# A change to a kernel

A Trainium2 kernel in raw Bass. Each change is traced through the code before it is run; then its result is given, and at the end why.

## The inputs

The reference program's inputs, by name, type and shape:

~~~text
x: float32 [2, 1024, 256]
ctx_1024: float32 [2, 154, 256]
mask_Bx1xSxS2_ik1: int32 [2, 1, 1024, 154]
L0_attn_Wq: float32 [16, 256, 64]
L0_attn_Wk: float32 [16, 256, 64]
L0_attn_Wv: float32 [16, 256, 64]
L0_attn_bq: float32 [16, 64]
L0_attn_bk: float32 [16, 64]
L0_attn_bv: float32 [16, 64]
L0_attn_Wo: float32 [1024, 256]
L0_attn_bo: float32 [256]
L0_xattn_W_out: float32 [256, 256]
L0_xattn_b_out: float32 [256]
L0_ffn_shared_w1: float32 [256, 1024]
L0_ffn_shared_b1: float32 [1024]
L0_ffn_shared_w2: float32 [1024, 256]
L0_ffn_shared_b2: float32 [256]
L0_ffn_router_w: float32 [256, 8]
L0_ffn_router_b: float32 [8]
L0_ffn_exp_w1: float32 [8, 256, 1024]
L0_ffn_exp_b1: float32 [8, 1024]
L0_ffn_exp_w2: float32 [8, 1024, 256]
L0_ffn_exp_b2: float32 [8, 256]
~~~

## The kernel

This version passes the check below. Parts that the changes do not touch are left out, as marked.

~~~python
# ... lines 1 to 4 stand in the diff
F32 = mybir.dt.float32
F32R = mybir.dt.float32r
BF16 = mybir.dt.bfloat16
I32 = mybir.dt.int32
U32 = mybir.dt.uint32
ALU = mybir.AluOpType
ACT = mybir.ActivationFunctionType
AX = mybir.AxisListType
ds = bass.ds
P = 128
EPS = 1e-5
MASKED = -1e30
FREE = 1
FREE_H = 2
CROSS_MASKED = -1e20
class Chain:
    def __init__(self, eng, sem):
        self.eng, self.sem, self.base, self.k, self.turn, self.per = eng, sem, 0, 0, 0, 0
    def loop(self, turn, per):
        self.base += self.k
        self.turn, self.per, self.k = turn, per, 0
    def end(self, turns):
        assert self.k == self.per, (self.k, self.per)
        self.base += turns * self.per
        self.turn, self.per, self.k = 0, 0, 0
# ... lines 30 to 33 left out
def decoder_layer(nc, x, ctx, mask, wq, wk, wv, bq, bk, bv, wo, bo, w_out, b_out,
                  sw1, sb1, sw2, sb2, rw, rb, ew1, eb1, ew2, eb2, out):
    NB, S, D = x.shape
    H, _, DH = wq.shape
    K2 = ctx.shape[1]
    F = sw1.shape[1]
    NE = rw.shape[1]
    T = NB * S
    NT = T // P
    TB = S // P
    C = D // P
    NP = H // 2
    HD = H * DH
    J = HD // P
    FJ = F // P
# ... lines 49 to 53 left out
    BLK = 256
# ... lines 55 to 58 left out
    with ExitStack() as stack:
        def sb(name, shape, dt=F32):
            return stack.enter_context(nc.sbuf_tensor(name, shape, dt))
        def sem(name):
            return stack.enter_context(nc.semaphore(name))
        x_sb = sb("x_sb", [P, NT, D])
        xT_hi = sb("xT_hi", [P, C, T], F32R)
        xT_lo = sb("xT_lo", [P, C, T], F32R)
        wo_sb = sb("wo_sb", [P, J, D])
        ctx_diag = sb("ctx_diag", [P, NB, C, HC, K2])
        v_main = sb("v_main", [P, NB, H, V1])
        v_rest = sb("v_rest", [P, NB, H, V1])
        w_outT = sb("w_outT", [P, C, D])
        rw_sb = sb("rw_sb", [P, C, NE])
        ident = sb("ident", [P, P])
# ... lines 74 to 79 stand in the diff
        rb_b = sb("rb_b", [P, NE])
        b1T = sb("b1T", [P, (NE + 1) * FJ])
        mean_var = sb("mean_var", [P, NT, 2])
# ... lines 83 to 85 left out
        logits = sb("logits", [P, NT, NE])
        weight = sb("weight", [P, 2, NT])
        dest = sb("dest", [P, 2, NT], U32)
# ... lines 89 to 96 stand in the diff
            a = arena[:, place[0]:place[0] + words]
            place[0] += words
            assert place[0] <= arena.shape[1], place[0]
            if dt is not F32:
                a = a.bitcast(dt)
            names = "abcd"[:len(shape)]
            if len(shape) > 1:
                a = a.rearrange(f"p ({' '.join(names)}) -> p {' '.join(names)}",
                                **{n: s for n, s in zip(names, shape)})
            return a
        place_r = [0]
        def region_r(*shape):
            words = int(np.prod(shape))
            a = arena_r[:, place_r[0]:place_r[0] + words]
            place_r[0] += words
            assert place_r[0] <= arena_r.shape[1], place_r[0]
            names = "abcd"[:len(shape)]
            if len(shape) > 1:
                a = a.rearrange(f"p ({' '.join(names)}) -> p {' '.join(names)}",
                                **{n: s for n, s in zip(names, shape)})
# ... lines 117 to 127 stand in the diff
        wout_in = region(C, D)
        place[0] -= NB * 2 * D + 2 * P + C * D
        prob = [region(S) for _ in range(2)]
        probT = [region(TB, P) for _ in range(2)]
        neg_max = region(2)
# ... lines 133 to 138 stand in the diff
        o_tile = [region(HD) for _ in range(2)]
        oT = [region(J, P) for _ in range(2)]
        xn2 = [region(D) for _ in range(2)]
        xn2T = [region(C, P) for _ in range(2)]
        mask_in = [region(K2, dt=I32) for _ in range(2)]
        mask_add = [region(K2 // 2, dt=BF16) for _ in range(2)]
        energy = [region(UH, K2) for _ in range(2)]
# ... lines 146 to 174 left out
        hot1, hot2, eq, cand, masked, shifted, expd, both, pos, picked, jm8, pos2 = [
            route[:, i] for i in range(12)]
# ... lines 177 to 190 left out
        o_dram = nc.dram_tensor("attention_out", [T, HD], F32, kind="Internal").ap()
        x3_dram = nc.dram_tensor("x3", [T, D], F32, kind="Internal").ap()
        ys = nc.dram_tensor("y_sorted", [MAX_BLOCKS * BLK, D], F32, kind="Internal").ap()
        sc = stack.enter_context(nc.psum_tensor("sc", [P, 4 * 512], F32))
        tp = [stack.enter_context(nc.psum_tensor(f"tp{i}", [P, 512], F32)) for i in range(2)]
        acc = [stack.enter_context(nc.psum_tensor(f"acc{i}", [P, 512], F32)) for i in range(2)]
        def pair(name):
            return [sem(name + "_even"), sem(name + "_odd")]
        pool_step, vector_step = sem("pool_step"), sem("vector_step")
        x_in, small_in, w_in, rows_in, rest_in, zeros_ready, xs_zero = [sem(n) for n in (
            "x_in", "small_in", "w_in", "rows_in", "rest_in", "zeros_ready", "xs_zero")]
        consts_ready, prep_turned, prep_copied = sem("consts_ready"), sem("prep_turned"), sem("prep_copied")
        stats_done, rstd_done = sem("stats_done"), sem("rstd_done")
        xn_ready, xn_turned, xT_hi_ready, xT_ready = [pair(n) for n in (
# ... lines 205 to 212 stand in the diff
        o_staged, mask_staged, mask_ready = pair("o_staged"), pair("mask_staged"), pair("mask_ready")
        o_turned, o_turned_dve, o_turned_act, y_done = [pair(n) for n in (
            "o_turned", "o_turned_dve", "o_turned_act", "y_done")]
        var_done, rstd2_done = pair("var_done"), pair("rstd2_done")
        xn2_ready, xn2_turned, xn2_taken = [pair(n) for n in ("xn2_ready", "xn2_turned", "xn2_taken")]
        energy_done, shifted_done, cexp_done, p_turned, pm_taken, pr_taken, cpv_done = [pair(n) for n in (
            "energy_done", "shifted_done", "cexp_done", "p_turned", "pm_taken", "pr_taken", "cpv_done")]
        o2_ready, o2_turned, o2_taken, y2_done, x3_stored, logits_done, logits_taken = [pair(n) for n in (
            "o2_ready", "o2_turned", "o2_taken", "y2_done", "x3_stored", "logits_done", "logits_taken")]
        gap_ready, route_exp_done, both_ready, counted, experts_ready, dest_ready, scattered = [sem(n) for n in (
            "gap_ready", "route_exp_done", "both_ready", "counted", "experts_ready", "dest_ready", "scattered")]
        o_free, x3_free = sem("o_free"), pair("x3_free")
        b2_in, w1_in, w2_in, xb_in = [sem(n) for n in ("b2_in", "w1_in", "w2_in", "xb_in")]
        w1_hi_ready, w1_ready, w2_hi_ready, w2_ready = [sem(n) for n in (
            "w1_hi_ready", "w1_ready", "w2_hi_ready", "w2_ready")]
        xb_turned, xb_hi_ready, xb_ready = [sem(n) for n in ("xb_turned", "xb_hi_ready", "xb_ready")]
        h_done, gelu_done, h_ready, ffn_done, ffn_taken = [sem(n) for n in (
            "h_done", "gelu_done", "h_ready", "ffn_done", "ffn_taken")]
        yb_taken, y_stored, gathered, final_done, out_stored = (
            sem("yb_taken"), sem("y_stored"), pair("gathered"), sem("final_done"), sem("out_stored"))
        xf = x.rearrange("b (t p) d -> p (b t) d", p=P)
        of = out.rearrange("b (t p) d -> p (b t) d", p=P)
# ... lines 235 to 244 stand in the diff
            sp.dma_start(x_sb[:, 0:NT // 2, :], xf[:, 0:NT // 2, :]).then_inc(x_in, 16)
            sp.dma_start(x_sb[:, NT // 2:NT, :], xf[:, NT // 2:NT, :]).then_inc(x_in, 16)
            for b in range(NB):
                sp.dma_start(ctx_in[:, b, 0, :], ctx[b, 0:P, :]).then_inc(small_in, 16)
                sp.dma_start(ctx_in[0:KR, b, 1, :], ctx[b, P:K2, :]).then_inc(small_in, 16)
            for k, w in enumerate((bq, bk, bv)):
                sp.dma_start(bias_in[k * NP:(k + 1) * NP, :], w.rearrange("(p h) d -> p (h d)", h=2)).then_inc(small_in, 16)
# ... lines 252 to 265 stand in the diff
                with sp.Fori(0, TB // 2) as j:
                    jj = b * (TB // 2) + j
                    for u in range(2):
                        sp.wait_ge(o_turned[u], jj + FREE)
                        sp.dma_start(o_tile[u], o_dram[ds((jj * 2 + u) * P, P), :]).then_inc(o_staged[u], 16)
                        sp.wait_ge(mask_ready[u], jj + FREE)
                        sp.dma_start(mask_in[u], mask[ds(b, 1), 0, ds((j * 2 + u) * P, P), :]
                                     .rearrange("a p k -> (a p) k")).then_inc(mask_staged[u], 16)
            for u in range(2):
                sp.wait_ge(logits_taken[u], NT // 2 + FREE)
# ... lines 276 to 282 left out
            with sp.Fori(0, MAX_BLOCKS) as n:
                e = sp.value_load(block_expert[0:1, ds(n, 1)], min_val=0, max_val=NE - 1)
                sp.wait_ge(w1_ready, n * 2 + 2)
                sp.dma_start(w1_raw, ew1[ds(e, 1)].rearrange("a (c p) f -> p (a c) f", p=P)).then_inc(w1_in, 16)
                sp.wait_ge(scattered, 16 * 2 * NT)
                sp.wait_ge(xb_turned, n + FREE)
                sp.dma_start(xb, xs[ds(n * BLK, BLK), :].rearrange("(t p) d -> p t d", p=P)).then_inc(xb_in, 16)
                sp.wait_ge(w2_ready, n * 4 + 4)
                sp.dma_start(w2_raw, ew2[ds(e, 1)].rearrange("a (c p) f -> p (a c) f", p=P)).then_inc(w2_in, 16)
            with sp.Fori(0, NT) as t:
                sp.wait_ge(final_done, t + 1)
                sp.dma_start(of[:, ds(t, 1), :], x_sb[:, ds(t, 1), :]).then_inc(out_stored, 16)
            sp.wait_ge(out_stored, 16 * NT)
# ... lines 296 to 303 stand in the diff
            step(pool.tensor_copy(identb[:], ident[:]))
            step(pool.memset(causal[:], 0.0))
            step(pool.affine_select(out=causal[:], in_=causal[:], compare_op=ALU.is_ge, fill=MASKED, base=0,
# ... lines 307 to 309 left out
                                    pattern=[[1, P]], channel_multiplier=-1))
            step(pool.affine_select(out=head_of[:], in_=ones[:, 0:HC], compare_op=ALU.is_ge, fill=0.0, base=0,
                                    pattern=[[-CD, HC]], channel_multiplier=1))
# ... lines 313 to 320 stand in the diff
            for r in range(UH):
                step(pool.memset(v_rest[r * RS:r * RS + KR, :, r::UH, CD:V1], 1.0))
            step(pool.iota(jm8, [[0, NT], [1, NE]], base=-NE, channel_multiplier=0,
# ... lines 324 to 337 left out
                pool.dma_start(dst[:], src.partition_broadcast(P)).then_inc(rows_in, 16)
            pool.wait_ge(stats_done, 1)
            step(pool.tensor_scalar(rstd[:], mean_var[:, :, 1], EPS, None, ALU.add))
# ... lines 341 to 356 stand in the diff
            pool.sem_inc(zeros_ready, 1)
            with pool.Fori(0, NT // 2) as j:
# ... lines 359 to 362 left out
                for u in range(2):
                    pool.wait_ge(xn2_ready[u], j * 2 + 2)
                    pool.dma_start(x3_dram[ds((j * 2 + u) * P, P), :], xn2[u]).then_inc(x3_stored[u], 16)
                for u in range(2):
                    pool.wait_ge(x3_stored[u], j * 16 + 16)
                    pool.sem_inc(x3_free[u], 1)
            def w2_low(idx):
                for q in range(4):
                    pool.wait_ge(w2_hi_ready, idx * 4 + q + 1)
                    at = slice(q * FJ // 4, (q + 1) * FJ // 4)
# ... lines 373 to 384 left out
            pool.wait_ge(y_stored, 16 * MAX_BLOCKS + 16 * FREE)
# ... lines 386 to 390 left out
                                            bass.IndirectOffsetOnAxis(ap=dest[:, k, t:t + 1], axis=0)
                                            ).then_inc(gathered[t % 2], 16)
# ... lines 393 to 399 stand in the diff
            for t in range(NT):
                st = v.bn_stats(stats[:, t, :], x_sb[:, t, :])
# ... lines 402 to 407 left out
            for b in range(NB):
                for c in range(C):
                    for h in range(HC):
                        v.tensor_scalar(ctx_diag[:, b, c, h, :], sc[:, b * 512 + c * K2:b * 512 + (c + 1) * K2],
# ... lines 412 to 418 stand in the diff
                return v.tensor_tensor(xT_lo[:, :, at], tp[u][:, 0:D].rearrange("p (c t) -> p c t", c=C),
                                       xT_hi[:, :, at].bitcast(F32), ALU.subtract)
            v.wait_ge(rstd_done, 1)
            with v.Fori(0, NT // 2) as j:
                for u in range(2):
                    t = j * 2 + u
                    v.wait_ge(xn_turned[u], j + FREE)
                    v.tensor_scalar(xn[u], x_sb[:, ds(t, 1), :].rearrange("p a d -> p (a d)"),
                                    mean_var[:, ds(t, 1), 0], rstd[:, ds(t, 1)],
                                    ALU.subtract, ALU.mult).then_inc(xn_ready[u], 1)
# ... lines 429 to 471 stand in the diff
                step(v.tensor_tensor(x_tile(t), add, x_tile(t), ALU.add))
                step(v.scalar_tensor_tensor(x_tile(t), x_tile(t), 1.0, row, ALU.mult, ALU.add, accum_out=ln_sum[u]))
                step(v.tensor_scalar(ln_sum[u], ln_sum[u], -1.0 / D, None, ALU.mult))
                step(v.tensor_scalar(xn2[u], x_tile(t), ln_sum[u], None, ALU.add))
                step(v.tensor_tensor_reduce(ln_sq[u], xn2[u], xn2[u], 1.0, 0.0, ALU.mult, ALU.add, ln_var[u]))
                v.tensor_scalar(ln_var[u], ln_var[u], 1.0 / D, EPS, ALU.mult, ALU.add).then_inc(var_done[u], 1)
            def normalize(u, ln, jj):
                v.wait_ge(rstd2_done[u], jj * 2 + ln)
                v.tensor_scalar(xn2[u], xn2[u], ln_r[u], None, ALU.mult).then_inc(xn2_ready[u], 1)
            v.wait_ge(rows_in, 64)
            with v.Fori(0, NT // 2) as jj:
                step.loop(jj, 2 * (5 + NQ + 1 + 5))
                for u in range(2):
                    v.wait_ge(mask_staged[u], jj * 16 + 16)
                    v.wait_ge(energy_done[u], jj * NQ + FREE)
                    v.tensor_scalar(mask_add[u], mask_in[u], 0.0, CROSS_MASKED, ALU.is_equal, ALU.mult
                                    ).then_inc(mask_ready[u], 1)
                for u in range(2):
                    v.wait_ge(o_turned[u], jj + 1 + FREE)
                    v.tensor_copy(oT[u][:, 0:4, :].rearrange("p a b -> p (a b)"), sc[:, u * 1024:u * 1024 + 512]
                                  ).then_inc(o_turned_dve[u], 1)
                for u in range(2):
                    v.wait_ge(y_done[u], jj + 1)
                    v.wait_ge(x3_free[u], jj + FREE)
# ... lines 496 to 583 left out
            def hidden_parts(m):
                for k in range(FJ // 2):
                    at = slice(2 * k, 2 * k + 2)
# ... lines 587 to 592 left out
            def w1_low(idx):
                for q in range(2):
                    v.wait_ge(w1_hi_ready, idx * 2 + q + 1)
                    at = slice(q * F // 2, (q + 1) * F // 2)
# ... lines 597 to 613 left out
            def expert_block(n, last):
# ... lines 615 to 618 left out
                v.wait_ge(ffn_done, n + (NSH + 1 + FREE))
                v.wait_ge(y_stored, n * 16 + 16 * FREE)
# ... lines 621 to 624 left out
                v.sem_inc(ffn_taken, 1)
# ... lines 626 to 637 left out
            for t in range(NT):
                v.wait_ge(gathered[t % 2], (t // 2 + 1) * 32)
                step(v.scalar_tensor_tensor(x_sb[:, t, :], y_got[0][:, t % 2, :], weight[:, 0, t:t + 1],
                                            x_sb[:, t, :], ALU.mult, ALU.add))
                v.scalar_tensor_tensor(x_sb[:, t, :], y_got[1][:, t % 2, :], weight[:, 1, t:t + 1],
                                       x_sb[:, t, :], ALU.mult, ALU.add).then_inc(final_done, 1)
# ... lines 644 to 683 stand in the diff
                    act.wait_ge(o_turned[u], jj + 1 + FREE)
                    act.activation(oT[u][:, 4:8, :].rearrange("p a b -> p (a b)"), sc[:, u * 1024 + 512:(u + 1) * 1024],
                                   ACT.Copy).then_inc(o_turned_act[u], 1)
                def take_xn2(ln):
                    for u in range(2):
                        act.wait_ge(xn2_turned[u], jj * 2 + ln)
                        turned_rows = tp[u][:, 0:D].rearrange("p (c t) -> p c t", c=C)
# ... lines 691 to 703 left out
                for k in range(2 * NQ):
                    u, q = k % 2, k // 2
                    act.wait_ge(p_turned[u], jj * NQ + q + 1)
                    act.activation(pmT[u].rearrange("p a b -> p (a b)"), tp[u][:], ACT.Copy).then_inc(pm_taken[u], 1)
# ... lines 708 to 717 left out
            def w1_high(idx):
                act.wait_ge(w1_in, idx * 16 + 16)
                for q in range(2):
                    at = slice(q * F // 2, (q + 1) * F // 2)
                    act.activation(w1_hi[:, :, at], w1_raw[:, :, at], ACT.Copy).then_inc(w1_hi_ready, 1)
            def w2_high(q):
                at = slice(q * FJ // 4, (q + 1) * FJ // 4)
                act.activation(w2_hi[:, at, :], w2_raw[:, at, :], ACT.Copy).then_inc(w2_hi_ready, 1)
            def hidden(m, first_bias, w2_idx):
                for k in range(FJ // 2):
                    act.wait_ge(h_done, m * (FJ // 2) + k + 1)
                    act.wait_ge(h_ready, m * (FJ // 2) + k + FREE_H - 1)
                    for i in range(2):
                        y = act.activation(h_raw[k % 2][:, i, :], sc[:, k * 512 + i * BLK:k * 512 + (i + 1) * BLK], ACT.Gelu,
                                           bias=b1T[:, ds(first_bias + 2 * k + i, 1)])
# ... lines 733 to 737 left out
            def next_block(n):
                act.wait_ge(xb_turned, n + 1 + FREE)
                act.activation(xb_hi.rearrange("p a b -> p (a b)"), tp[0][:], ACT.Copy).then_inc(xb_hi_ready, 1)
                w1_high(n + 1)
            def expert_block(n, last):
# ... lines 743 to 747 left out
                act.dma_start(ys[ds(n * BLK, BLK), :].rearrange("(t p) d -> p t d", p=P), yb).then_inc(y_stored, 16)
# ... lines 749 to 757 left out
            with act.Fori(0, MAX_BLOCKS - 1) as n:
                expert_block(n, False)
# ... lines 760 to 766 stand in the diff
            for b in range(NB):
                for c in range(C):
                    at = b * 512 + c * K2
                    pe.transpose(sc[:, at:at + P], ctx_in[:, b, 0, c * P:(c + 1) * P], ident[:])
                    pe.transpose(sc[:, at + P:at + K2], ctx_in[0:KR, b, 1, c * P:(c + 1) * P], ident[0:KR, 0:KR])
            for ci in range(C):
# ... lines 773 to 777 left out
            pe.transpose(sc[:, 1536 + P:1536 + P + nb1], b1_in[0:nb1, :], ident[0:nb1, 0:nb1]).then_inc(prep_turned, 1)
            with pe.Fori(0, NT // 2) as j:
                for u in range(2):
                    pe.wait_ge(xn_ready[u], j + 1)
                    pe.wait_ge(xT_ready[u], j + FREE)
                    for c in range(C):
                        tr = pe.transpose(tp[u][:, c * P:(c + 1) * P], xn[u][:, c * P:(c + 1) * P], ident[:])
                    tr.then_inc(xn_turned[u], 1)
# ... lines 786 to 848 stand in the diff
            with pe.Fori(0, NB) as b:
                with pe.Fori(0, TB // 2) as j:
                    jj = b * (TB // 2) + j
                    for u in range(2):
                        pe.wait_ge(o_staged[u], jj * 16 + 16)
                        for r in range(J):
                            tr = pe.transpose(sc[:, u * 1024 + r * P:u * 1024 + (r + 1) * P],
                                              o_tile[u][:, r * P:(r + 1) * P], ident[:])
                        tr.then_inc(o_turned[u], 1)
                    for u in range(2):
                        pe.wait_ge(o_turned_dve[u], jj + 1)
                        pe.wait_ge(o_turned_act[u], jj + 1)
                        pe.wait_ge(logits_taken[u], jj + FREE)
                        for r in range(J):
                            mm = pe.matmul(acc[u][:, 0:D], oT[u][:, r, :], wo_sb[:, r, :], start=(r == 0), stop=(r == J - 1))
                        mm.then_inc(y_done[u], 1)
                    def turn_xn2(ln):
                        for u in range(2):
                            pe.wait_ge(xn2_ready[u], jj * 2 + ln)
                            for c in range(C):
                                tr = pe.transpose(tp[u][:, c * P:(c + 1) * P], xn2[u][:, c * P:(c + 1) * P], ident[:])
                            tr.then_inc(xn2_turned[u], 1)
                    turn_xn2(1)
                    def energies(k):
# ... lines 873 to 877 left out
                        for a in range(2):
# ... lines 879 to 882 left out
                            mm = pe.matmul(bank.rearrange("p (h k) -> p h k", h=2), identb[:],
# ... lines 884 to 887 left out
                    for k in range(2 * NQ):
# ... lines 889 to 898 left out
                        at = q * UH * V1
# ... lines 900 to 902 left out
                        for r in range(UH):
                            mm = pe.matmul(acc[u][:, at + r * V1:at + (r + 1) * V1], pmT[u][:, r, :],
# ... lines 905 to 907 left out
                    for u in range(2):
                        pe.wait_ge(o2_ready[u], jj + 1)
                        for c in range(C):
                            tr = pe.transpose(tp[u][:, c * P:(c + 1) * P], o2[u][:, c * P:(c + 1) * P], ident[:])
                        tr.then_inc(o2_turned[u], 1)
                    for u in range(2):
                        pe.wait_ge(o2_taken[u], jj + 1)
                        for c in range(C):
                            mm = pe.matmul(acc[u][:, 0:D], o2T[u][:, c, :], w_outT[:, c, :], start=(c == 0), stop=(c == C - 1))
                        mm.then_inc(y2_done[u], 1)
                    turn_xn2(2)
                    for u in range(2):
                        pe.wait_ge(xn2_taken[u], jj * 2 + 2)
                        for c in range(C):
                            mm = pe.matmul(acc[u][:, 0:NE], xn2T[u][:, c, :], rw_sb[:, c, :], start=(c == 0), stop=(c == C - 1))
# ... lines 923 to 927 left out
            def ffn_in(idx, x_hi, x_lo):
                for k in range(FJ):
                    if k % 4 == 0:
                        pe.wait_ge(w1_ready, idx * 2 + k // 4 + 1)
                    at = slice(k * P, (k + 1) * P)
                    terms = [(w, x, c) for w, x in ((w1_hi, x_hi), (w1_lo, x_hi), (w1_hi, x_lo)) for c in range(C)]
                    for i, (w, x, c) in enumerate(terms):
                        mm = pe.matmul(sc[:, k * BLK:(k + 1) * BLK], w[:, c, at], x(c),
# ... lines 936 to 938 left out
            def ffn_out(m, idx):
                pe.wait_ge(ffn_taken, m + FREE)
                for k in range(FJ):
# ... lines 942 to 944 left out
                    for tt in range(TT):
                        rows = slice(tt * P, (tt + 1) * P)
                        for i, (h, w) in enumerate(((h_hi, w2_hi), (h_hi, w2_lo), (h_lo, w2_hi))):
                            mm = pe.matmul(acc[tt][:, 0:D], h[:, k, rows], w[:, k, :],
# ... lines 949 to 995 left out
~~~

## The check

Each version is built for the chip and then run in the instruction-level simulator with its race detector on. The run must end, and the outputs must be finite and agree with the reference within bounds. A version can fail by a data race, a semaphore race, a deadlock, NaN or inf, wrong values, a read of memory that it has not written, or a refusal by the build. The simulator fills memory that was never written with NaN and refuses most reads of bytes that still belong to an earlier tile. The race detector takes semaphore waits and drains, with what follows from them, as order. Queue order serves between TensorE's matmuls and transposes, except in the row-tile case below; on another engine it does not order a compute instruction's write after an earlier compute instruction's read, whatever the distance. It also counts as data races, when nothing orders them, two engines on one PSUM bank and 32-partition quadrant, reads included; two matmuls from different row tiles of one tiling mode into one bank and quadrant; and two Pool instructions in which different Q7 cores both read or both write the same 16 partitions, the cores being counted from each operand's start partition. A wait on an engine's compute instruction covers its earlier compute instructions. Most reads of SBUF or PSUM bytes last written under another tensor's name are refused, padding included.

## Change 1, to the kernel above

~~~diff
--- before.py
+++ after.py
@@ -1,4 +1,4 @@
-from contextlib import ExitStack
+from contextlib import ExitStack, contextmanager
 import numpy as np
 import concourse.bass as bass
 from concourse import mybir
@@ -74,6 +74,7 @@
         identb = sb("identb", [P, P], BF16)
         causal = sb("causal", [P, P], BF16)
         bias_qkv = sb("bias_qkv", [P, 3, NP])
+        bias_now = sb("bias_now", [P, 3])
         bo_b = sb("bo_b", [P, D])
         bout_b = sb("bout_b", [P, D])
         sb2_b = sb("sb2_b", [P, D])
@@ -89,8 +90,8 @@
         block_expert = sb("block_expert", [P, MAX_BLOCKS], I32)
         zero_rows = sb("zero_rows", [P, D])
         head_of = sb("head_of", [P, HC])
-        arena = sb("arena", [P, 12800])
-        arena_r = sb("arena_r", [P, 13312], F32R)
+        arena = sb("arena", [P, 12288])
+        arena_r = sb("arena_r", [P, 13824], F32R)
         place = [0]
         def region(*shape, dt=F32):
             words = int(np.prod(shape))
@@ -117,11 +118,9 @@
             return a
         xn = [region(D) for _ in range(2)]
         w_pair = region(3, C, P)
-        q_pad = [region(S) for _ in range(2)]
-        kT = region(S)
-        o_turn = region(TB, P)
-        vT = region(S)
-        v_pair = region(TB, P)
+        fresh = [region(S // 2) for _ in range(2)]
+        o_turn = [region(TB, P) for _ in range(2)]
+        v_pair = [region(TB, P) for _ in range(2)]
         ctx_in = region(NB, 2, D)
         bias_in = region(P)
         b1_in = region(P)
@@ -133,6 +132,10 @@
         row_sum = region(2 * TB)
         row_inv = region(2 * TB)
         w_pair_hi, w_pair_lo = region_r(3, C, P), region_r(3, C, P)
+        q_hi = [[region_r(S) for _ in range(2)] for _ in range(2)]
+        q_lo = [[region_r(S) for _ in range(2)] for _ in range(2)]
+        k_hi = [region_r(S) for _ in range(2)]
+        k_lo = [region_r(S) for _ in range(2)]
         place[0] = 0
         UH = 4
         NQ = H // UH
@@ -205,8 +208,8 @@
             "xn_ready", "xn_turned", "xT_hi_ready", "xT_ready")]
         w_hi_ready, w_lo_ready = sem("w_hi_ready"), sem("w_lo_ready")
         o_stored, x3_loaded = sem("o_stored"), sem("x3_loaded")
-        w_pair_in, proj_done, q_taken, k_taken, v_taken = [sem(n) for n in (
-            "w_pair_in", "proj_done", "q_taken", "k_taken", "v_taken")]
+        w_pair_in, proj_done, fresh_ready, hi_ready, lo_ready, v_turned, v_taken = [sem(n) for n in (
+            "w_pair_in", "proj_done", "fresh_ready", "hi_ready", "lo_ready", "v_turned", "v_taken")]
         turned, turned_taken = pair("turned"), pair("turned_taken")
         scores_done, max_done, exp_done, pv_done, o_taken = [sem(n) for n in (
             "scores_done", "max_done", "exp_done", "pv_done", "o_taken")]
@@ -235,10 +238,20 @@
         STEPS = 2 * TB
         TURNS = NB * NP
         chunks = [[(s % 2, 0, s // 2 + 1)] if s // 2 < 4 else [(0, 0, 4), (1, 4, s // 2 - 3)] for s in range(STEPS)]
-        fills = [[1 + sum(cb == k for r in range(s + 1) for cb, _, _ in chunks[r]) for k in range(2)]
+        fills = [[sum(cb == k for r in range(s + 1) for cb, _, _ in chunks[r]) for k in range(2)]
                  for s in range(STEPS)]
         FILLS = fills[-1][0]
-        assert fills[-1] == [FILLS, FILLS]
+        assert fills[-1] == [FILLS, FILLS] and NB == 2
+        SLOTS = [("q", 0, 0), ("q", 1, 1), ("k", 0, 2), ("k", 1, 3), ("v", 0, 4), ("turn", 0, 0), ("v", 1, 5), ("turn", 1, 1)]
+        UNITS, QK, HALVES = 6, 4, 2
+        SPLIT_AT = len(SLOTS)
+        HS = S // 2
+        def attention(turn, loop):
+            with loop(0, NP - 1) as p:
+                turn(p, 0, True, True)
+                turn(p, 1, True, True)
+            turn(NP - 1, 0, True, False)
+            turn(NP - 1, 1, False, False)
         block = stack.enter_context(nc.Block())
         @block.sync
         def _(sp):
@@ -252,14 +265,16 @@
             sp.dma_start(b1_in[0:NE * FJ, :], eb1.rearrange("e (j p) -> (e j) p", p=P)).then_inc(small_in, 16)
             sp.dma_start(b1_in[NE * FJ:(NE + 1) * FJ, :], sb1.rearrange("(j p) -> j p", p=P)).then_inc(small_in, 16)
             sp.dma_start(wout_in, w_out.rearrange("(c p) d -> p c d", p=P)).then_inc(small_in, 16)
-            with sp.Fori(0, NB) as b:
-                with sp.Fori(0, NP) as p:
-                    sp.wait_ge(w_lo_ready, b * NP + p + FREE)
-                    for k, w in enumerate((wq, wk, wv)):
-                        for c in range(C):
-                            sp.dma_start(w_pair[:, k, c, :].rearrange("e (h d) -> e h d", h=2),
-                                         w[ds(2 * p, 2), c * P:(c + 1) * P, :].rearrange("h e d -> e h d")
-                                         ).then_inc(w_pair_in, 16)
+            def load_pair(p):
+                for k, w in enumerate((wq, wk, wv)):
+                    for c in range(C):
+                        sp.dma_start(w_pair[:, k, c, :].rearrange("e (h d) -> e h d", h=2),
+                                     w[ds(2 * p, 2), c * P:(c + 1) * P, :].rearrange("h e d -> e h d")
+                                     ).then_inc(w_pair_in, 16)
+            load_pair(0)
+            with sp.Fori(0, NP - 1) as p:
+                sp.wait_ge(w_lo_ready, p + 1)
+                load_pair(p + 1)
             sp.wait_ge(o_taken, TURNS * STEPS + FREE)
             sp.wait_ge(o_stored, TURNS * TB * 16)
             with sp.Fori(0, NB) as b:
@@ -296,8 +311,9 @@
         @block.gpsimd
         def _(pool):
             step = Chain(pool, pool_step)
-            for signal in (w_lo_ready, o_free, *x3_free):
+            for signal in x3_free:
                 pool.sem_inc(signal, FREE)
+            pool.sem_inc(o_free, FREE_H)
             step(pool.memset(ident[:], 0.0))
             step(pool.affine_select(out=ident[:], in_=ident[:], compare_op=ALU.not_equal, fill=1.0, base=0,
                                     pattern=[[-1, P]], channel_multiplier=1))
@@ -313,8 +329,6 @@
             step(pool.affine_select(out=head_of[:], in_=head_of[:], compare_op=ALU.is_ge, fill=0.0, base=CD - 1,
                                     pattern=[[CD, HC]], channel_multiplier=-1))
             step(pool.memset(power[:], -0.5))
-            step(pool.memset(q_pad[0][DH:P, :], 0.0))
-            step(pool.memset(q_pad[1][0:DH, :], 0.0))
             step(pool.memset(v_rest[:], 0.0))
             step(pool.memset(v_main[:], 1.0))
             step(pool.memset(tile_base[:, 0, :], 0.0))
@@ -341,16 +355,47 @@
             pool.tensor_tensor(rstd[:], rstd[:], power[:], ALU.pow).then_inc(rstd_done, 1)
             for n in range(MAX_BLOCKS * TT):
                 pool.dma_start(xs[n * P:(n + 1) * P, :], zero_rows[:]).then_inc(xs_zero, 16)
-            with pool.Fori(0, NB) as b:
-                with pool.Fori(0, NP) as p:
-                    it = b * NP + p
-                    pool.wait_ge(w_hi_ready, it + 1)
-                    pool.tensor_tensor(w_pair_lo, w_pair, w_pair_hi.bitcast(F32), ALU.subtract).then_inc(w_lo_ready, 1)
-                    for i in range(TB):
-                        pool.wait_ge(o_taken, it * STEPS + 2 * i + 2 + FREE)
-                        pool.dma_start(o_dram[ds(b * S + i * P, P), ds(p * P, P)], o_turn[:, i, :]).then_inc(o_stored, 16)
-                    pool.wait_ge(o_stored, (it + 1) * (TB * 16))
-                    pool.sem_inc(o_free, 1)
+            def weights_low(p):
+                pool.wait_ge(w_hi_ready, p + 1)
+                pool.tensor_tensor(w_pair_lo, w_pair, w_pair_hi.bitcast(F32), ALU.subtract).then_inc(w_lo_ready, 1)
+            def low_parts(t, b, slot):
+                what, half, k = SLOTS[slot]
+                at = slice(half * HS, (half + 1) * HS)
+                if what in "qk":
+                    if not isinstance(t, int) or t * QK + k > 0:
+                        pool.wait_ge(lo_ready, t * QK + k)
+                    pool.wait_ge(hi_ready, t * QK + k + 1)
+                if what == "q":
+                    for h in range(2):
+                        rows = slice(h * DH, (h + 1) * DH)
+                        i = pool.tensor_tensor(q_lo[b][h][rows, at], fresh[k % 2][rows, :], q_hi[b][h][rows, at].bitcast(F32),
+                                               ALU.subtract)
+                    i.then_inc(lo_ready, 1)
+                if what == "k":
+                    pool.tensor_tensor(k_lo[b][:, at], fresh[k % 2], k_hi[b][:, at].bitcast(F32), ALU.subtract
+                                       ).then_inc(lo_ready, 1)
+            def turn(p, b, next_turn, next_pair):
+                it = p * NB + b
+                for s in range(STEPS):
+                    if next_turn and s == 0:
+                        pool.wait_ge(w_lo_ready, p + b + 1)
+                    if next_turn and s < len(SLOTS):
+                        low_parts(it + 1, 1 - b, s)
+                    if s == SPLIT_AT and next_pair and b == 0:
+                        pool.wait_ge(lo_ready, (it + 2) * QK)
+                        weights_low(p + 1)
+                    if s % 2:
+                        pool.wait_ge(o_taken, it * STEPS + s + 1 + FREE)
+                        pool.dma_start(o_dram[b * S + s // 2 * P:b * S + (s // 2 + 1) * P, ds(p * P, P)],
+                                       o_turn[b][:, s // 2, :]).then_inc(o_stored, 16)
+                pool.wait_ge(o_stored, (it + 1) * (TB * 16))
+                pool.sem_inc(o_free, 1)
+            weights_low(0)
+            pool.wait_ge(w_lo_ready, 1)
+            for slot in range(len(SLOTS)):
+                low_parts(0, 0, slot)
+            attention(turn, pool.Fori)
+            pool.wait_ge(lo_ready, TURNS * QK)
             pool.wait_ge(o_taken, TURNS * STEPS + FREE)
             for u in range(2):
                 step(pool.memset(pr[u], 0.0))
@@ -393,7 +438,7 @@
         @block.vector
         def _(v):
             step = Chain(v, vector_step)
-            for signal in (*xT_ready, *mask_ready, *logits_taken, ffn_taken, o_taken):
+            for signal in (*xT_ready, *mask_ready, *logits_taken, ffn_taken, o_taken, turned_taken[0]):
                 v.sem_inc(signal, FREE)
             v.sem_inc(h_ready, FREE_H)
             v.wait_ge(x_in, 32)
@@ -412,7 +457,15 @@
                                         head_of[:, h:h + 1], None, ALU.mult)
                 v.tensor_copy(v_main[:, b, :, 0:CD], ctx_in[:, b, 0, :].rearrange("p (h d) -> p h d", d=CD))
             v.tensor_copy(w_outT[:].rearrange("p c d -> p (c d)"), sc[:, 1024:1536])
-            v.tensor_copy(bias_qkv[:].rearrange("p a b -> p (a b)"), sc[:, 1536:1536 + 3 * NP])
+            v.tensor_scalar(bias_qkv[:, 0, :], sc[:, 1536:1536 + NP], DH ** -0.5, None, ALU.mult)
+            step(v.tensor_copy(bias_qkv[:, 1:3, :].rearrange("p a b -> p (a b)"), sc[:, 1536 + NP:1536 + 3 * NP]))
+            v.tensor_copy(bias_now[:], bias_qkv[:, :, 0])
+            for b in range(2):
+                for h in range(2):
+                    other = slice((1 - h) * DH, (2 - h) * DH)
+                    for q in (q_hi, q_lo):
+                        v.tensor_scalar(q[b][h][other, :], x_sb[other, 0:S // D, :].rearrange("p a d -> p (a d)"),
+                                        0.0, None, ALU.mult)
             v.tensor_copy(b1T[:], sc[:, 1536 + P:1536 + P + (NE + 1) * FJ]).then_inc(prep_copied, 1)
             def low_part(t, u):
                 at = ds(t * P, P)
@@ -429,43 +482,61 @@
                 for u in range(2):
                     v.wait_ge(xT_hi_ready[u], j + 1)
                     low_part(j * 2 + u, u).then_inc(xT_ready[u], 1)
-            def scaled_q(it):
-                v.wait_ge(proj_done, it * 3 + 1 + FREE)
-                for h in range(2):
-                    rows = slice(h * DH, (h + 1) * DH)
-                    q = v.tensor_scalar(q_pad[h][rows, :], sc[rows, 0:S], bias_qkv[rows, 0, ds(p, 1)],
-                                        DH ** -0.5, ALU.add, ALU.mult)
-                q.then_inc(q_taken, 1)
+            def high_parts(t, b, slot):
+                what, half, k = SLOTS[slot]
+                at = slice(half * HS, (half + 1) * HS)
+                if what in "qk":
+                    v.wait_ge(fresh_ready, t * UNITS + k + 1)
+                if what == "q":
+                    for h in range(2):
+                        rows = slice(h * DH, (h + 1) * DH)
+                        i = v.tensor_copy(q_hi[b][h][rows, at], fresh[k % 2][rows, :])
+                    i.then_inc(hi_ready, 1)
+                if what == "k":
+                    v.tensor_copy(k_hi[b][:, at], fresh[k % 2]).then_inc(hi_ready, 1)
+                if what == "turn":
+                    v.wait_ge(v_turned, t * HALVES + k + 1)
+                    v.tensor_copy(v_pair[b][:, half * 4:half * 4 + 4, :].rearrange("p a b -> p (a b)"), acc[1][:]
+                                  ).then_inc(v_taken, 1)
             def row_max(it, s):
                 n = (s // 2 + 1) * P
                 v.wait_ge(scores_done, it * STEPS + s + 1)
                 v.tensor_reduce(neg_max[:, s % 2:s % 2 + 1], sc[:, (s % 2) * 1024:(s % 2) * 1024 + n], AX.X, ALU.max,
                                 negate=True).then_inc(max_done, 1)
-            with v.Fori(0, NB) as b:
-                with v.Fori(0, NP) as p:
-                    it = b * NP + p
-                    step.loop(it, STEPS)
-                    scaled_q(it)
-                    v.wait_ge(turned[0], it * FILLS + 1)
-                    v.tensor_copy(v_pair[:, 0:4, :].rearrange("p a b -> p (a b)"), tp[0][:]).then_inc(turned_taken[0], 1)
-                    row_max(it, 0)
-                    row_max(it, 1)
-                    for s in range(STEPS):
-                        for k, t0, m in chunks[s]:
-                            if k == 0:
-                                v.wait_ge(turned[0], it * FILLS + fills[s][0])
-                                v.tensor_copy(probT[s % 2][:, t0:t0 + m, :].rearrange("p a b -> p (a b)"),
-                                              tp[0][:, 0:m * P]).then_inc(turned_taken[0], 1)
-                        if s + 2 < STEPS:
-                            row_max(it, s + 2)
-                        v.wait_ge(exp_done, it * STEPS + s + 1)
-                        step(v.reciprocal(row_inv[:, s:s + 1], row_sum[:, s:s + 1]))
-                        v.wait_ge(pv_done, it * STEPS + s + 1)
-                        if s == 0:
-                            v.wait_ge(o_free, it + FREE)
-                        v.tensor_scalar(o_turn[:, s // 2, (s % 2) * DH:(s % 2 + 1) * DH],
-                                        acc[s % 2][:, 0:DH], row_inv[:, s:s + 1], None, ALU.mult).then_inc(o_taken, 1)
-            step.end(TURNS)
+            def turn(p, b, next_turn, next_pair):
+                it = p * NB + b
+                if next_turn:
+                    v.tensor_copy(bias_now[:].unsqueeze(2), bias_qkv[:, :, ds(p + b, 1)])
+                for s in range(STEPS):
+                    for k, t0, m in chunks[s]:
+                        if k == 0:
+                            v.wait_ge(turned[0], it * FILLS + fills[s][0])
+                            v.tensor_copy(probT[s % 2][:, t0:t0 + m, :].rearrange("p a b -> p (a b)"),
+                                          tp[0][:, 0:m * P]).then_inc(turned_taken[0], 1)
+                    if s + 2 < STEPS:
+                        row_max(it, s + 2)
+                    elif next_turn:
+                        row_max(it + 1, s + 2 - STEPS)
+                    if next_turn and 1 <= s <= len(SLOTS):
+                        high_parts(it + 1, 1 - b, s - 1)
+                    v.wait_ge(exp_done, it * STEPS + s + 1)
+                    step(v.reciprocal(row_inv[:, s:s + 1], row_sum[:, s:s + 1]))
+                    v.wait_ge(pv_done, it * STEPS + s + 1)
+                    if s == 0:
+                        v.wait_ge(o_free, it + FREE_H - 1)
+                    v.tensor_scalar(o_turn[b][:, s // 2, (s % 2) * DH:(s % 2 + 1) * DH],
+                                    acc[0][:, 0:DH], row_inv[:, s:s + 1], None, ALU.mult).then_inc(o_taken, 1)
+            for slot in range(len(SLOTS)):
+                high_parts(0, 0, slot)
+            row_max(0, 0)
+            row_max(0, 1)
+            @contextmanager
+            def counted_loop(first, end):
+                with v.Fori(first, end) as p:
+                    step.loop(p, NB * STEPS)
+                    yield p
+                step.end(end - first)
+            attention(turn, counted_loop)
             def x_tile(t):
                 return x_sb[:, ds(t, 1), :].rearrange("p a d -> p (a d)")
             def residual(t, u, add, row):
@@ -644,40 +715,56 @@
         @block.scalar
         def _(act):
             act.sem_inc(y_stored, 16 * FREE)
+            act.sem_inc(turned_taken[1], FREE)
             with act.Fori(0, NT // 2) as j:
                 for u in range(2):
                     act.wait_ge(xn_turned[u], j + 1 + FREE)
                     act.activation(xT_hi[:, :, ds((j * 2 + u) * P, P)], tp[u][:, 0:D].rearrange("p (c t) -> p c t", c=C),
                                    ACT.Copy).then_inc(xT_hi_ready[u], 1)
             act.wait_ge(prep_copied, 1)
+            def weights_high(p):
+                act.wait_ge(w_pair_in, p * (16 * 3 * C) + 16 * 3 * C)
+                act.activation(w_pair_hi, w_pair, ACT.Copy).then_inc(w_hi_ready, 1)
+            def take_projection(t, b, slot):
+                what, half, k = SLOTS[slot]
+                if what == "turn":
+                    return
+                if k >= 2:
+                    act.wait_ge(lo_ready, t * QK + k - 1)
+                elif not isinstance(t, int) or t > 0:
+                    act.wait_ge(v_turned, t * HALVES + k - 1)
+                act.wait_ge(proj_done, t * UNITS + k + 1)
+                kind = "qkv".index(what)
+                act.activation(fresh[k % 2], acc[1][:], ACT.Identity, bias=bias_now[:, kind:kind + 1],
+                               scale=DH ** -0.5 if what == "q" else 1.0).then_inc(fresh_ready, 1)
             def softmax(it, s):
                 n = (s // 2 + 1) * P
                 act.wait_ge(max_done, it * STEPS + s + 1)
                 act.activation(prob[s % 2][:, 0:n], sc[:, (s % 2) * 1024:(s % 2) * 1024 + n], ACT.Exp,
                                bias=neg_max[:, s % 2:s % 2 + 1], accum_out=row_sum[:, s:s + 1]).then_inc(exp_done, 1)
-            with act.Fori(0, NB) as b:
-                with act.Fori(0, NP) as p:
-                    it = b * NP + p
-                    act.wait_ge(w_pair_in, (it + 1) * (16 * 3 * C))
-                    act.wait_ge(proj_done, it * 3 + FREE)
-                    act.activation(w_pair_hi, w_pair, ACT.Copy).then_inc(w_hi_ready, 1)
-                    act.wait_ge(proj_done, it * 3 + 2 + FREE)
-                    act.activation(kT, sc[:, 1024:2048], ACT.Identity, bias=bias_qkv[:, 1, ds(p, 1)]).then_inc(k_taken, 1)
-                    act.wait_ge(proj_done, it * 3 + 3 + FREE)
-                    act.activation(vT, sc[:, 0:1024], ACT.Identity, bias=bias_qkv[:, 2, ds(p, 1)]).then_inc(v_taken, 1)
-                    act.wait_ge(turned[1], it * FILLS + 1)
-                    act.activation(v_pair[:, 4:8, :].rearrange("p a b -> p (a b)"), tp[1][:], ACT.Copy
-                                   ).then_inc(turned_taken[1], 1)
-                    softmax(it, 0)
-                    softmax(it, 1)
-                    for s in range(STEPS):
-                        for k, t0, m in chunks[s]:
-                            if k == 1:
-                                act.wait_ge(turned[1], it * FILLS + fills[s][1])
-                                act.activation(probT[s % 2][:, t0:t0 + m, :].rearrange("p a b -> p (a b)"),
-                                               tp[1][:, 0:m * P], ACT.Copy).then_inc(turned_taken[1], 1)
-                        if s + 2 < STEPS:
-                            softmax(it, s + 2)
+            def turn(p, b, next_turn, next_pair):
+                it = p * NB + b
+                for s in range(STEPS):
+                    for k, t0, m in chunks[s]:
+                        if k == 1:
+                            act.wait_ge(turned[1], it * FILLS + fills[s][1])
+                            act.activation(probT[s % 2][:, t0:t0 + m, :].rearrange("p a b -> p (a b)"),
+                                           tp[1][:, 0:m * P], ACT.Copy).then_inc(turned_taken[1], 1)
+                    if s + 2 < STEPS:
+                        softmax(it, s + 2)
+                    elif next_turn:
+                        softmax(it + 1, s + 2 - STEPS)
+                    if next_turn and s < len(SLOTS):
+                        take_projection(it + 1, 1 - b, s)
+                    if s == SPLIT_AT and next_pair and b == 0:
+                        act.wait_ge(proj_done, (it + 2) * UNITS)
+                        weights_high(p + 1)
+            weights_high(0)
+            for slot in range(len(SLOTS)):
+                take_projection(0, 0, slot)
+            softmax(0, 0)
+            softmax(0, 1)
+            attention(turn, act.Fori)
             act.wait_ge(zeros_ready, 1)
             with act.Fori(0, NT // 2) as jj:
                 for u in range(2):
@@ -760,7 +847,7 @@
             expert_block(MAX_BLOCKS - 1, True)
         @block.tensor
         def _(pe):
-            for signal in (proj_done, *xn_turned, *o_turned, *energy_done, xb_turned, ffn_done):
+            for signal in (*xn_turned, *o_turned, *energy_done, xb_turned, ffn_done):
                 pe.sem_inc(signal, FREE)
             pe.wait_ge(consts_ready, 1)
             pe.wait_ge(small_in, 16 * (2 * NB + 6))
@@ -786,63 +873,76 @@
             for u in range(2):
                 pe.wait_ge(xT_ready[u], NT // 2 + FREE)
             pe.wait_ge(prep_copied, 1)
-            def project(b, k, at):
-                for n in range(S // 512):
-                    tokens = ds(b * S + n * 512, 512)
-                    terms = [(w, x, c) for w, x in ((w_pair_hi, xT_hi), (w_pair_lo, xT_hi), (w_pair_hi, xT_lo))
-                             for c in range(C)]
-                    for i, (w, x, c) in enumerate(terms):
-                        mm = pe.matmul(sc[:, at + n * 512:at + (n + 1) * 512], w[:, k, c, :], x[:, c, tokens],
-                                       start=(i == 0), stop=(i == len(terms) - 1))
+            def project(t, b, slot):
+                what, half, k = SLOTS[slot]
+                if what == "turn":
+                    pe.wait_ge(fresh_ready, t * UNITS + 5 + k)
+                    for m in range(4):
+                        tr = pe.transpose(acc[1][:, m * P:(m + 1) * P], fresh[k][:, m * P:(m + 1) * P], ident[:])
+                    tr.then_inc(v_turned, 1)
+                    return
+                if what == "v" and half == 1:
+                    pe.wait_ge(v_taken, t * HALVES + 1)
+                elif k > 0:
+                    pe.wait_ge(fresh_ready, t * UNITS + k)
+                elif not isinstance(t, int) or t > 0:
+                    pe.wait_ge(v_taken, t * HALVES)
+                kind = "qkv".index(what)
+                tokens = slice(b * S + half * HS, b * S + (half + 1) * HS)
+                terms = [(w, x, c) for w, x in ((w_pair_hi, xT_hi), (w_pair_lo, xT_hi), (w_pair_hi, xT_lo))
+                         for c in range(C)]
+                for i, (w, x, c) in enumerate(terms):
+                    mm = pe.matmul(acc[1][:], w[:, kind, c, :], x[:, c, tokens],
+                                   start=(i == 0), stop=(i == len(terms) - 1))
                 mm.then_inc(proj_done, 1)
-            def scores(s):
+            def scores(it, b, s):
                 i, h = s // 2, s % 2
                 n = (i + 1) * P
                 at = h * 1024
+                if s == 0:
+                    pe.wait_ge(lo_ready, it * QK + QK)
                 for n0 in range(0, n, 512):
                     w = min(512, n - n0)
-                    diag = n0 + w == n
-                    mm = pe.matmul(sc[:, at + n0:at + n0 + w], q_pad[h][:, i * P:(i + 1) * P], kT[:, n0:n0 + w],
-                                   start=True, stop=not diag)
+                    last = n0 + w == n
+                    for r, (q, k) in enumerate(((q_hi, k_hi), (q_lo, k_hi), (q_hi, k_lo))):
+                        pe.matmul(sc[:, at + n0:at + n0 + w], q[b][h][:, i * P:(i + 1) * P], k[b][:, n0:n0 + w],
+                                  start=(r == 0), stop=(r == 2 and not last))
                 pe.matmul(sc[:, at + n - P:at + n], identb[:], causal[:], start=False, stop=True
                           ).then_inc(scores_done, 1)
-            with pe.Fori(0, NB) as b:
-                with pe.Fori(0, NP) as p:
-                    it = b * NP + p
-                    pe.wait_ge(w_lo_ready, it + 1 + FREE)
-                    project(b, 0, 0)
-                    project(b, 1, 1024)
-                    pe.wait_ge(q_taken, it + 1)
-                    project(b, 2, 0)
-                    pe.wait_ge(v_taken, it + 1)
-                    for k in range(2):
-                        for m in range(4):
-                            tr = pe.transpose(tp[k][:, m * P:(m + 1) * P], vT[:, (k * 4 + m) * P:(k * 4 + m + 1) * P],
+            def turn(p, b, next_turn, next_pair):
+                it = p * NB + b
+                for s in range(STEPS):
+                    i, h = s // 2, s % 2
+                    pe.wait_ge(exp_done, it * STEPS + s + 1)
+                    for k, t0, m in chunks[s]:
+                        pe.wait_ge(turned_taken[k], it * FILLS + fills[s][k] - 1 + FREE)
+                        for r in range(m):
+                            tr = pe.transpose(tp[k][:, r * P:(r + 1) * P], prob[h][:, (t0 + r) * P:(t0 + r + 1) * P],
                                               ident[:])
                         tr.then_inc(turned[k], 1)
-                    pe.wait_ge(k_taken, it + 1)
-                    scores(0)
-                    scores(1)
-                    for s in range(STEPS):
-                        i, h = s // 2, s % 2
-                        pe.wait_ge(exp_done, it * STEPS + s + 1)
-                        for k, t0, m in chunks[s]:
-                            pe.wait_ge(turned_taken[k], it * FILLS + fills[s][k] - 1)
-                            for r in range(m):
-                                tr = pe.transpose(tp[k][:, r * P:(r + 1) * P], prob[h][:, (t0 + r) * P:(t0 + r + 1) * P],
-                                                  ident[:])
-                            tr.then_inc(turned[k], 1)
-                        if s + 2 < STEPS:
-                            scores(s + 2)
-                        pe.wait_ge(o_taken, it * STEPS + max(s - 1, 0) + FREE)
-                        for k, t0, m in chunks[s]:
-                            pe.wait_ge(turned_taken[k], it * FILLS + fills[s][k])
-                            if s == 0:
-                                pe.wait_ge(turned_taken[1], it * FILLS + 1)
-                            for r in range(t0, t0 + m):
-                                mm = pe.matmul(acc[h][:, 0:DH], probT[h][:, r, :], v_pair[:, r, h * DH:(h + 1) * DH],
-                                               start=(r == 0), stop=(r == i))
-                        mm.then_inc(pv_done, 1)
+                    if s + 2 < STEPS:
+                        scores(it, b, s + 2)
+                    elif next_turn:
+                        scores(it + 1, 1 - b, s + 2 - STEPS)
+                    if next_turn and s < len(SLOTS):
+                        if s == 0:
+                            pe.wait_ge(w_lo_ready, p + b + 1)
+                        project(it + 1, 1 - b, s)
+                    if s == 0:
+                        pe.wait_ge(v_taken, it * HALVES + HALVES)
+                    pe.wait_ge(o_taken, it * STEPS + s + FREE)
+                    for k, t0, m in chunks[s]:
+                        pe.wait_ge(turned_taken[k], it * FILLS + fills[s][k] + FREE)
+                        for r in range(t0, t0 + m):
+                            mm = pe.matmul(acc[0][:, 0:DH], probT[h][:, r, :], v_pair[b][:, r, h * DH:(h + 1) * DH],
+                                           start=(r == 0), stop=(r == i))
+                    mm.then_inc(pv_done, 1)
+            pe.wait_ge(w_lo_ready, 1)
+            for slot in range(len(SLOTS)):
+                project(0, 0, slot)
+            scores(0, 0, 0)
+            scores(0, 0, 1)
+            attention(turn, pe.Fori)
             pe.wait_ge(o_taken, TURNS * STEPS + FREE)
             pe.wait_ge(w_in, 32)
             pe.wait_ge(rest_in, 16 * UH * NB)
~~~

### Trace

1. Hunks in order.
- Import of `contextmanager`; `bias_now` [P,3] added; `arena` shrinks by 512 words, `arena_r` grows by 512.
- Regions: `q_pad`, `kT`, `vT` go; `fresh[2]`, doubled `o_turn` and `v_pair`, and F32R `q_hi/q_lo/k_hi/k_lo` come.
- Semaphores: `fresh_ready`, `hi_ready`, `lo_ready`, `v_turned` replace `q_taken`, `k_taken`; `fills` loses its leading 1; `SLOTS` and `attention` appear.
- SP loads weights once per pair. Pool gets `low_parts`, `weights_low`, `turn`. Vector gets scaled bias, zero rows, `high_parts`, `turn`. ACT gets `take_projection`. PE projects into `acc[1]`, PV goes to `acc[0]`, and the next turn overlaps the current one.

2. Sizes. `w_outT` fills sc[1024:1536], so C=2, D=256; S=1024, TB=8, J=8, hence DH=64, H=16, NP=8, TURNS=16. `arena_r`: 2×768 + 8×1024 + 4×1024 = 13824, exactly the new size. `arena`: 512+768+1024+2048+2048 = 6400, then prob 2048, probT 2048 and 34 small words, 10530 of 12288. Later regions are partly left out, so their fit is not settled here. SBUF as a whole grows by only three words. PSUM stays at 4+2+2 banks.

3. `chunks`: for s<8 even s fills bank 0 and odd s bank 1; from s=8 both. FILLS=12 each. The first transpose waits 1-1+FREE = 1, met by the initial inc of `turned_taken[0]` (Vector) and `[1]` (ACT); PV waits one more than the fill number with FREE. At turn 15, fill 12, the values are 15·12+12 before and +13 after. They agree.

4. Weights. SP loads pair p+1 after `sp.wait_ge(w_lo_ready, p + 1)`; that Pool subtract followed `w_hi_ready`, so both readers of `w_pair` are done. ACT's `weights_high(p+1)` at s=8 waits `proj_done, (it + 2) * UNITS`: for p=0, 12, both turns' projections, so PE has left `w_pair_hi`. Pool's older read of it precedes the reload through `w_lo_ready`, then `w_pair_in`. Pair p needs (p+1)·96 on `w_pair_in`, and pair p+1 is issued only later, so no partial count can satisfy it. PE at turn (p,1) waits `p + b + 1` = p+2, the right pair.

5. `bias_now` is rewritten at the head of each Vector turn that has a `next_turn`. Might ACT read the old value at slot 0, since PE's `project` waits nothing after that copy? ACT at s=0 first runs `softmax(it, 2)`, waiting `max_done` it·16+3, which comes from a `row_max` later on Vector's queue than the copy. A wait on an engine's compute instruction covers its earlier compute instructions, so the new value is seen. The other direction: ACT's last read for turn `it` precedes `fresh_ready`, then PE's `v_turned`, which Vector waited for at s=8. Index: `p + b` gives p for turn (p,1) and p+1 for (p+1,0); maximum 7. The bias for q is prescaled, matching `scale=DH ** -0.5`.

6. `fresh` and `acc[1]`, turn t. ACT k=0 waits `v_turned` 2t-1, k=1 waits 2t, k=2..5 wait `lo_ready` 4t+k-1, which means Pool (and, through `hi_ready`, Vector) left that buffer. PE slots wait `fresh_ready` 6t+k before overwriting `acc[1]`; slot 5 waits 6t+5, slot 6 waits `v_taken` 2t+1, slot 7 waits 6t+6, next k=0 waits `v_taken` 2(t+1). One engine at a time holds that bank. `acc[0]` is guarded by `o_taken, it * STEPS + s + FREE`.

7. Can the interleaving block? Middle of turn t-1: PE s=2 needs `fresh_ready` 6t+2 from ACT s=1, which needs `row_max(3)` on Vector s=1 and `scores(3)` on PE s=1: earlier. ACT s=2 needs `lo_ready` 4t+1: Pool slot 0, needing Vector slot 0 at s=1. ACT s=4 needs 4t+3: Pool slot 2, behind `o_taken` of step 1 and Vector slot 2 at s=3, which needs ACT s=2. PE s=6 needs `v_taken` 2t+1 from Vector s=6; Vector reaches it after `row_max(8)`, whose scores PE issued just before. Vector slot 7 at s=8 needs PE s=7. PE s=14 wants `lo_ready` 4t+4, from Pool s=3. Every dependency points backward in the schedule.

8. Buffers of the two batches. `q_hi[b]`, `k_hi[b]`, `v_pair[b]` for turn t overwrite turn t-2's; `fresh_ready` descends from `proj_done`, issued on PE after turn t-2's scores and PVs. `lo` writes by Pool follow `hi_ready`. `o_turn[b]`: Vector waits `o_free` it+1; with FREE_H=2 that means turn it-2 was stored, and Pool increments after `o_stored` (it+1)·128. Turns 0 and 1 need 1 and 2.

9. Scores read all 128 rows of `q_hi[b][h]` and `q_lo[b][h]`. Who writes the other head's rows? The `tensor_scalar(... 0.0 ...)` from finite `x_sb` (4×256 = 1024 words), before `prep_copied`, which PE waits for. Input and output partitions match.

10. Pool cores: the h=1 subtract starts at partition 64, so its core 0 meets partitions that core 4 serves in the `k` subtract and `weights_low`. Each q or k slot opens with `pool.wait_ge(lo_ready, t * QK + k)`; `weights_low` waits `(it + 2) * QK`; the next q waits `w_lo_ready`; the later memsets follow `TURNS * QK`. The h=0 and h=1 halves touch different partitions. The Trainium skill warns that consecutive Pool instructions are no barrier.

11. Softmax state. `prob[s%2]` for s+2 is written after `max_done`, from scores issued behind the transposes of s. `neg_max` and `sc` reuse follow `exp_done`. `row_sum[:,0]` for turn it+1 is written at s=14 after `max_done`, later than Vector's reciprocal of step 0. `row_inv` reuse is ordered through `o_taken`, PE and `pv_done`. `probT` is rewritten after `turned`, behind PV s-2 on PE. Start flags: r==0 opens each 512-column bank and the causal matmul adds only to the last 128 columns.

12. Chain counts: one `step` per s, 32 per loop trip, equal to `NB * STEPS`; `end` adds 7·32, and the tail's 32 are taken up by the next `loop`. The new `step` over the bias copy precedes and is carried by `base`. `lo_ready` for `t=0,k=0` is skipped as no wait is needed.

13. Handover: SP waits every `o_taken` and `o_stored` before filling `o_tile`, which overlays `fresh` and `o_turn`; those are finished by then. Operands are legal: Pool touches only SBUF, Vector has one PSUM input, and F32R operands are written as F32R.

14. No fault was found. The riskiest new access is ACT's read of `bias_now`, closed by `act.wait_ge(max_done, it * STEPS + s + 1)` before it. The remaining doubt is the left-out arena layout after the shrink. The forecast is that the check will be met.

Verdict before the run: it passes the check (chance of passing: 86 in 100).

### Result

The version passed the check.

## Why change 1 passed

A near version failed with a data race:

~~~text
RaceCondition: Serialization hazard (Pool instruction with Q7 core 0 reading SBUF partitions 64-79 then Pool instruction with Q7 core 4 reading SBUF partitions 64-79): the earlier instruction is Pool instruction #93 and engine Pool is only synchronized with Pool instructions through #91 when the current instruction issues; two Q7 cores both reading, or both writing, the same 16 SBUF partitions at the same time can corrupt data and hang the Pool engine (seen on trn2 hardware). Make the Pool engine wait for the earlier instruction's completion before it issues the current one.
Earlier instruction:
[cut]
~~~

From that version to this one:

~~~diff
--- before.py
+++ after.py
@@ -363,4 +363,6 @@
                 at = slice(half * HS, (half + 1) * HS)
                 if what in "qk":
+                    if not isinstance(t, int) or t * QK + k > 0:
+                        pool.wait_ge(lo_ready, t * QK + k)
                     pool.wait_ge(hi_ready, t * QK + k + 1)
                 if what == "q":
@@ -376,7 +378,10 @@
                 it = p * NB + b
                 for s in range(STEPS):
+                    if next_turn and s == 0:
+                        pool.wait_ge(w_lo_ready, p + b + 1)
                     if next_turn and s < len(SLOTS):
                         low_parts(it + 1, 1 - b, s)
                     if s == SPLIT_AT and next_pair and b == 0:
+                        pool.wait_ge(lo_ready, (it + 2) * QK)
                         weights_low(p + 1)
                     if s % 2:
@@ -387,7 +392,9 @@
                 pool.sem_inc(o_free, 1)
             weights_low(0)
+            pool.wait_ge(w_lo_ready, 1)
             for slot in range(len(SLOTS)):
                 low_parts(0, 0, slot)
             attention(turn, pool.Fori)
+            pool.wait_ge(lo_ready, TURNS * QK)
             pool.wait_ge(o_taken, TURNS * STEPS + FREE)
             for u in range(2):
~~~

The place where it could most easily have broken is Pool's new run of subtracts in `low_parts`. For q, h=1, the operand starts at partition 64, so Q7 core 0 serves partitions 64-79; for k, and in `weights_low`, the operands start at 0, so core 4 serves them. Both kinds subtract from `fresh` or `w_pair` and read or write those partitions, so neighbours on Pool's queue need a completion wait between them.

The rule comes from the message: two cores both reading, or both writing, the same 16 partitions need the earlier instruction's completion before the next issues. The skill adds that consecutive Pool instructions are no barrier.

Here `pool.wait_ge(lo_ready, t * QK + k)` stands before each q or k slot but the very first, which `pool.wait_ge(w_lo_ready, 1)` covers, `pool.wait_ge(lo_ready, (it + 2) * QK)` before `weights_low(p + 1)`, `w_lo_ready` waits before the next turn's first slot, and `pool.wait_ge(lo_ready, TURNS * QK)` after the last turn.

The near version lacks exactly these waits. Its message has core 0 reading 64-79, then core 4 reading them: likely the q subtract for h=1 of the second q slot, then the subtract of the first k slot; by `weights_low`, ACT's `lo_ready` waits, through `w_hi_ready`, already cover the q subtracts. The printed message gives #93 against #91 but not the lines, so the pair is likely only. In the kernel before, Pool's subtract `w_pair_lo` always started at 0.

On a chip. No chip run of this version is shown, and a pass in the simulator leaves that open.

The trace in hindsight. Step 10 decided it: it names core 0 at start 64 against core 4 at start 0, and the four kinds of wait between them, just the lines the near version lacks. The numbers recount: 13824 words in `arena_r`, 10530 of 12288 in `arena`, 12 fills per bank, 32 chain steps per trip. Step 13 is false in one detail: `o_tile` takes words 0 to 2047 of `arena`, over `xn`, `w_pair` and most of `fresh`, and not over `o_turn`, which starts at word 2304 and lies mostly under `oT`; the handover waits it names still hold. Step 10's "Each q or k slot" leaves out the very first, which step 12 notes. Step 2 left the later arena regions open, as lines left out; the pass settles that they fit. Step 7's blocking order was traced only at selected slots; the pass settles that the run ends.

To carry over. When a change gives Pool compute instructions whose operands start at different partitions, check that a wait on the earlier one's completion separates each pair in which different cores both read or both write the same 16 partitions.
